# A change to a kernel

A Trainium2 kernel in Tile. Each change is traced through the code before it is run; then its result is given, and at the end why.

## The inputs

From the reference program:

~~~python
kernel_name = 'mk_sandwich_d1_jaxref_r4_4a7449'
_drawn_inputs = setup_inputs
def setup_inputs(seed: int=0):
    np.random.seed(seed)
    _w = jnp.asarray
    def _L0_attn_setup():
        import jax, jax.numpy as jnp
        import numpy as np
        import math
        HIDDEN = 512
        NUM_HEADS = 16
        HEAD_SIZE = HIDDEN // NUM_HEADS
        BATCH = 2
        SEQ = 512
        key = jax.random.key(seed)
        k_x, k_wq, k_bq, k_wo, k_bo = jax.random.split(key, 5)
        scale_in = 1.0 / math.sqrt(HIDDEN)
        return {'x': jax.random.normal(k_x, (BATCH, SEQ, HIDDEN), dtype=jnp.float32), 'Wqkv': jax.random.normal(k_wq, (HIDDEN, 3 * HIDDEN), dtype=jnp.float32) * scale_in, 'bqkv': jax.random.normal(k_bq, (3 * HIDDEN,), dtype=jnp.float32) * 0.01, 'Wo': jax.random.normal(k_wo, (HIDDEN, HIDDEN), dtype=jnp.float32) * scale_in, 'bo': jax.random.normal(k_bo, (HIDDEN,), dtype=jnp.float32) * 0.01}
    _L0_attn_in = _L0_attn_setup()
    def _L0_ffn_setup():
        import jax, jax.numpy as jnp
        import numpy as np
        ZERO_POINT = 128.0
        def _dequant(wq, scale):
            return (wq.astype(jnp.float32) - ZERO_POINT) * scale[:, None]
        key = jax.random.key(seed)
        ks = jax.random.split(key, 7)
        H, I = (512, 2048)
        B, S = (2, 512)
        hidden_state = jax.random.normal(ks[0], (B, S, H), dtype=jnp.float32)
        gate_w = jax.random.randint(ks[1], (I, H), 0, 64, dtype=jnp.int32)
        up_w = jax.random.randint(ks[2], (I, H), 0, 64, dtype=jnp.int32)
        down_w = jax.random.randint(ks[3], (H, I), 0, 64, dtype=jnp.int32)
        gate_scale = jax.random.uniform(ks[4], (I,), dtype=jnp.float32) * 0.02
        up_scale = jax.random.uniform(ks[5], (I,), dtype=jnp.float32) * 0.02
        down_scale = jax.random.uniform(ks[6], (H,), dtype=jnp.float32) * 0.02
        return {'hidden_state': hidden_state, 'gate_w': gate_w, 'gate_scale': gate_scale, 'up_w': up_w, 'up_scale': up_scale, 'down_w': down_w, 'down_scale': down_scale}
    _L0_ffn_in = _L0_ffn_setup()
    _d = {'L0_attn_x': _L0_attn_in['x'], 'L0_attn_Wqkv': _L0_attn_in['Wqkv'], 'L0_attn_bqkv': _L0_attn_in['bqkv'], 'L0_attn_Wo': _L0_attn_in['Wo'], 'L0_attn_bo': _L0_attn_in['bo'], 'L0_ffn_gate_w': _L0_ffn_in['gate_w'], 'L0_ffn_gate_scale': _L0_ffn_in['gate_scale'], 'L0_ffn_up_w': _L0_ffn_in['up_w'], 'L0_ffn_up_scale': _L0_ffn_in['up_scale'], 'L0_ffn_down_w': _L0_ffn_in['down_w'], 'L0_ffn_down_scale': _L0_ffn_in['down_scale']}
    _x0 = _d['L0_attn_x']
    _d['L0_attn_x'] = jax.random.normal(jax.random.fold_in(jax.random.key(seed), 1), (4, 1024, 512), dtype=_x0.dtype)
    del _x0
    return _d
def setup_inputs(seed=0):
    import zlib
    import numpy as np
    out = dict(_drawn_inputs(seed))
    spreads = {}
    factors = {}
    for name, (base, spread) in spreads.items():
        noise = np.random.default_rng([zlib.crc32(name.encode()), seed]).standard_normal(out[name].shape)
        drawn = base * np.exp(spread * noise) if base else spread * noise
        out[name] = jnp.asarray(drawn.astype(out[name].dtype))
    for name, factor in factors.items():
        out[name] = (out[name] * factor).astype(out[name].dtype)
    return out
~~~

## The kernel

This version passes the check below.

~~~python
import math
from contextlib import ExitStack
import concourse.bass as bass
import concourse.tile as tile
from concourse import mybir
from concourse.bass import ts
from concourse.masks import make_identity
from concourse._compat import with_exitstack
F32 = mybir.dt.float32
F32R = mybir.dt.float32r
BF16 = mybir.dt.bfloat16
I32 = mybir.dt.int32
AF = mybir.ActivationFunctionType
ALU = mybir.AluOpType
AX = mybir.AxisListType
P = 128
MASKED = -10000.0
ZERO_POINT = 128.0
EPS = 1e-5
EXACT = 4096.0 - ZERO_POINT
@with_exitstack
def tile_attn_ffn_sandwich(
    ctx: ExitStack,
    tc: tile.TileContext,
    x: bass.AP,
    wqkv: bass.AP,
    bqkv: bass.AP,
    wo: bass.AP,
    bo: bass.AP,
    gate_wt: bass.AP,
    gate_s: bass.AP,
    up_wt: bass.AP,
    up_s: bass.AP,
    down_wt: bass.AP,
    down_s: bass.AP,
    out: bass.AP,
):
    nc = tc.nc
    B, S, H = x.shape
    I = gate_wt.shape[1]
    HC = H // P
    D = 32
    HPB = P // D
    NJ = S // P
    NT = B * NJ
    IC = I // P
    GT = 4
    RSQ = 1.0 / math.sqrt(D)
    IB = 256
    pre = {}
    keep = ctx.enter_context(tc.tile_pool(name="keep", bufs=1))
    dram = ctx.enter_context(
        tc.tile_pool(name="between", bufs=1, space=bass.MemoryType.DRAM)
    )
    x2 = dram.tile([B, S, H], F32, tag="x2", name="x2")
    x3 = dram.tile([B, S, H], F32, tag="x3", name="x3")
    ident = keep.tile([P, P], F32, tag="ident", name="ident")
    make_identity(nc, ident)
    minus_half = keep.tile([P, 1], F32, tag="minus_half", name="minus_half")
    nc.gpsimd.memset(minus_half, -0.5)
    def mean_rstd(pool, tiles, name):
        n = len(tiles)
        mv = pool.tile([P, n, 2], F32, tag="mv", name=f"mv_{name}")
        for i, t in enumerate(tiles):
            st = pool.tile([P, 6], F32, tag="st", name=f"st_{name}_{i}")
            nc.vector.bn_stats(st, t)
            nc.vector.bn_aggr(mv[:, i, :], st)
        rs = pool.tile([P, n], F32, tag="rs", name=f"rs_{name}")
        nc.gpsimd.tensor_scalar_add(rs, mv[:, :, 1], EPS)
        nc.gpsimd.tensor_tensor(
            mv[:, :, 1], rs, minus_half.to_broadcast((P, n)), ALU.pow
        )
        return mv
    def normalized(dst, src, mv, i):
        nc.vector.tensor_scalar(
            dst, src, mv[:, i, 0:1], mv[:, i, 1:2], ALU.subtract, ALU.mult
        )
    def turned_load(dst, src):
        for k in range(4):
            nc.sync.dma_start(
                dst[k * 32 : (k + 1) * 32].rearrange("i c (a r) -> i c a r", r=32),
                src.rearrange("(a i) (c k r) -> k i c a r", i=32, k=4, r=32)[k],
            )
    def weight_blocks(k):
        return (
            gate_wt.rearrange("(c p) i -> p c i", p=P)[:, :, ts(k, IB)],
            up_wt.rearrange("(c p) i -> p c i", p=P)[:, :, ts(k, IB)],
            down_wt.rearrange("(k p) h -> p k h", p=P)[:, ts(k, IB // P), :],
        )
    with ExitStack() as actx:
        pctx = actx.enter_context(ExitStack())
        wproj = pctx.enter_context(tc.tile_pool(name="a_proj", bufs=1))
        pxn = pctx.enter_context(tc.tile_pool(name="a_xn", bufs=3))
        def right(name, bufs):
            return actx.enter_context(tc.tile_pool(name=name, bufs=bufs, side="right"))
        e1, e2, e3, p4 = right("a_e1", 1), right("a_e2", 2), right("a_e3", 3), right("a_4", 4)
        cpool = right("a_w", 1)
        p1, p2, p3 = right("a_1", 1), right("a_2", 2), right("a_3", 3)
        ppt = right("a_pt", 3)
        ps_st = actx.enter_context(
            tc.tile_pool(name="a_st", bufs=1, space=bass.MemoryType.PSUM)
        )
        ps_big = actx.enter_context(
            tc.tile_pool(name="a_big", bufs=2, space=bass.MemoryType.PSUM)
        )
        ps_acc = actx.enter_context(
            tc.tile_pool(name="a_acc", bufs=1, space=bass.MemoryType.PSUM)
        )
        ps_own = actx.enter_context(
            tc.tile_pool(name="a_own", bufs=1, space=bass.MemoryType.PSUM)
        )
        wsrc = wqkv.rearrange("(c p) n -> p c n", p=P)
        w_in = {}
        def load_w(hb, parts):
            for which in parts:
                t = wproj.tile([P, HC, P], F32, tag=f"w{which}{hb}", name=f"w{which}{hb}")
                o = which * H + hb * P
                nc.scalar.dma_start(t, wsrc[:, :, o : o + P])
                w_in[which, hb] = t
        wo_sb = cpool.tile([P, HC, H], F32, tag="wo", name="wo_sb")
        b_sb = cpool.tile([P, 3 * HC], F32, tag="b_in", name="b_sb")
        bo_sb = e1.tile([P, H], F32, tag="bo", name="bo_sb")
        nc.scalar.dma_start(b_sb, bqkv)
        load_w(0, range(2))
        rest = [lambda: load_w(0, [2])]
        for hb in range(1, HC):
            rest += [lambda hb=hb, k=k: load_w(hb, [k]) for k in range(3)]
        rest += [
            lambda: nc.scalar.dma_start(wo_sb, wo.rearrange("(c p) n -> p c n", p=P)),
            lambda: nc.scalar.dma_start(bo_sb, bo.to_broadcast((P, H))),
        ]
        bq_sb = cpool.tile([P, HC], F32, tag="bq", name="bq_sb")
        nc.vector.tensor_scalar_mul(bq_sb, b_sb[:, :HC], RSQ)
        ident_bf = cpool.tile([P, P], BF16, tag="ident_bf", name="ident_bf")
        nc.vector.tensor_copy(ident_bf, ident)
        bound = cpool.tile([P, P], F32, tag="bound", name="bound")
        nc.gpsimd.memset(bound, 3.0e38)
        nc.gpsimd.affine_select(
            out=bound, in_=bound, compare_op=ALU.is_ge, fill=MASKED, base=0,
            pattern=[[-1, P]], channel_multiplier=1,
        )
        zero = cpool.tile([P, 1], F32, tag="zero", name="zero")
        nc.gpsimd.memset(zero, 0.0)
        masked = cpool.tile([P, 1], F32, tag="masked", name="masked")
        nc.gpsimd.memset(masked, MASKED)
        ones = cpool.tile([P, D], F32, tag="ones", name="ones")
        nc.gpsimd.memset(ones, 1.0)
        ones_bf = cpool.tile([P, P], BF16, tag="ones_bf", name="ones_bf")
        nc.gpsimd.memset(ones_bf, 1.0)
        sel = cpool.tile([P, P], BF16, tag="sel", name="sel")
        nc.gpsimd.memset(sel, 0.0)
        for h in range(HPB):
            nc.gpsimd.memset(sel[h * D : h * D + 3, h * D : (h + 1) * D], 1.0)
        behind = e1.tile([P, S], F32, tag="behind", name="behind")
        nc.gpsimd.iota(
            behind, pattern=[[-1, S]], base=S - 1, channel_multiplier=0,
            allow_small_or_imprecise_dtypes=True,
        )
        vl = e1.tile([P, S + 1], F32, tag="vl", name="vl")
        nc.gpsimd.memset(vl[:, S : S + 1], 0.0)
        least = [
            cpool.tile([P, 4, HPB], F32, tag=f"least{g}", name=f"least{g}")
            for g in range(S // 512)
        ]
        for g, t in enumerate(least):
            nc.gpsimd.memset(t, -MASKED)
        nc.gpsimd.affine_select(
            out=least[-1], in_=least[-1], compare_op=ALU.is_gt, fill=3.0e38,
            base=4 * P - 1, pattern=[[-P, 4], [0, HPB]], channel_multiplier=-1,
        )
        left = cpool.tile([P, 4, HPB, D], F32, tag="left", name="left")
        nc.gpsimd.memset(left, 0.0)
        upper = left.bitcast(BF16)[:, :, :, 1::2]
        blocks = [
            src[r * P : (r + 1) * P, k * 512 : (k + 1) * 512]
            for src in (gate_wt, up_wt, down_wt)
            for r in range(src.shape[0] // P)
            for k in range(src.shape[1] // 512)
        ]
        fits = keep.tile([1, 1], I32, tag="fits", name="fits")
        greatest = keep.tile([P, len(blocks)], F32, tag="greatest", name="greatest")
        v_turned = dram.tile([B, HC, 2, P, 512], F32, tag="v_turned", name="v_turned")
        actx.enter_context(
            tc.manual_schedule(
                engines={
                    mybir.EngineType.PE, mybir.EngineType.Activation,
                    mybir.EngineType.DVE, mybir.EngineType.Pool, mybir.EngineType.SP,
                }
            )
        )
        G = S // 512
        steps = [(b, hb, g) for b in range(B) for hb in range(HC) for g in range(G)]
        at = {}
        n_periods = 0
        for step in steps:
            at[step] = n_periods
            n_periods += 4 * (step[2] + 1)
        direct = steps[-2:]
        WAIT = 1
        LEAD = 12
        state = {"p": -LEAD}
        begun = []
        def begin(ahead, f):
            begun.append((state["p"] + ahead, f))
        def begin_due():
            for t, f in [w for w in begun if w[0] <= state["p"]]:
                begun.remove((t, f))
                f()
        later = []
        def beside(shape, name, dtype=F32):
            state["banks"] = state.get("banks", 0) + 1
            first = state.get("first", False) and not state.get("last")
            state["first"] = False
            pool, tag = (ps_own, "own") if first else (ps_big, "big")
            return pool.tile(shape, dtype, tag=tag, name=name)
        def by_columns(out, pairs):
            for c, (lhsT, rhs) in enumerate(pairs):
                for k in range(P // D):
                    nc.tensor.matmul(
                        out[k * D : (k + 1) * D, :],
                        lhsT=lhsT[:, k * D : (k + 1) * D],
                        rhs=rhs,
                        start=(c == 0),
                        stop=(c == len(pairs) - 1),
                    )
        def maxima(step, jj, k, halves, alone=False):
            b, hb, g = step
            if ("nm", step) not in state:
                state["nm", step] = e3.tile(
                    [P, 2, 4, HPB], F32, tag="nm", name=f"nm_{b}_{hb}_{g}"
                )
            nm = state["nm", step]
            qT, kT = state["q", b, hb], state["k", b, hb]
            j = 4 * g + jj
            n = min((j + 1) * P - 512 * k, 512)
            for u in halves:
                pool, tag = (ps_st, "st") if alone and u else (ps_big, "big")
                sc = pool.tile(
                    [P, 2, 512], F32, tag=tag,
                    name=f"sc_{b}_{hb}_{j}_{k}_{u}",
                )
                for h in (2 * u, 2 * u + 1):
                    nc.tensor.matmul(
                        sc[:, h % 2, :n],
                        lhsT=qT[h * D : (h + 1) * D, ts(j, P)],
                        rhs=kT[h * D : (h + 1) * D, 512 * k : 512 * k + n],
                        start=True,
                        stop=True,
                    )
                if k == g:
                    nc.vector.tensor_tensor(
                        sc[:, :, n - P : n], sc[:, :, n - P : n],
                        bound.unsqueeze(1).to_broadcast((P, 2, P)), ALU.min,
                    )
                nc.vector.tensor_reduce(
                    nm[:, k, jj, 2 * u : 2 * u + 2], sc[:, :, :n], AX.X, ALU.max, negate=True
                )
        def shift_parts(step):
            g = step[2]
            nm = state["nm", step]
            m = nm[:, 0]
            if g:
                nc.vector.tensor_tensor(m, m, nm[:, 1], ALU.min)
            nc.vector.tensor_tensor(left[:, :, :, 0], m, least[g], ALU.min)
            for k in range(2):
                nc.vector.tensor_tensor(
                    left[:, :, :, k + 1], left[:, :, :, k], upper[:, :, :, k], ALU.subtract
                )
        def shift_rows(step):
            b, hb, g = step
            pm = beside([P, 4, P], f"pm_{b}_{hb}_{g}", BF16)
            for jj in range(4):
                nc.tensor.transpose(
                    pm[:, jj, :], upper[:, jj].rearrange("p h d -> p (h d)"), ident_bf
                )
            mT = p2.tile([P, 512], BF16, tag="mT", name=f"mT_{b}_{hb}_{g}")
            nc.scalar.copy(mT, pm.rearrange("p j n -> p (j n)"))
            state["mT", step] = mT
        def masked_part(step):
            b, hb, g = step
            mT = state["mT", step]
            pb = beside([P, 512], f"pb_{b}_{hb}_{g}")
            nc.tensor.matmul(pb, lhsT=sel, rhs=mT, start=True, stop=True)
            t1 = e2.tile([P, 512], F32, tag="t1", name=f"t1_{b}_{hb}_{g}")
            nc.scalar.activation(t1, pb, AF.Exp, bias=masked)
            t2 = e2.tile([P, 512], F32, tag="t2", name=f"t2_{b}_{hb}_{g}")
            def counts():
                if g == G - 1:
                    nc.gpsimd.memset(t1[:, 511:512], 0.0)
                nc.gpsimd.tensor_tensor(t2, behind[:, ts(g, 512)], t1, ALU.mult)
            def sums():
                nc.gpsimd.tensor_tensor(t1, t1, vl[:, 512 * g + 1 : 512 * g + 513], ALU.mult)
            def shared():
                sums()
                emitted["shared", step] = state["p"]
            later[:0] = (counts, shared)
            state["extra", step] = t1, t2
        def weights(step, c, halves):
            b, hb, g = step
            qT, kT, mT = state["q", b, hb], state["k", b, hb], state["mT", step]
            q0 = max(c * P, 512 * g)
            n = 512 * (g + 1) - q0
            st = {}
            for u in halves:
                pool, tag = (ps_big, "big") if u and len(halves) > 1 else (ps_st, "st")
                st[u] = pool.tile([P, 2, 512], F32, tag=tag, name=f"st_{b}_{hb}_{g}_{c}_{u}")
            heads = [h for u in halves for h in (2 * u, 2 * u + 1)]
            for h in heads:
                nc.tensor.matmul(
                    st[h // 2][:, h % 2, :n],
                    lhsT=ones_bf[h * D : h * D + 3, :],
                    rhs=mT[h * D : h * D + 3, 512 - n :],
                    start=True,
                    stop=False,
                )
            for h in heads:
                nc.tensor.matmul(
                    st[h // 2][:, h % 2, :n],
                    lhsT=kT[h * D : (h + 1) * D, ts(c, P)],
                    rhs=qT[h * D : (h + 1) * D, q0 : q0 + n],
                    start=False,
                    stop=True,
                )
            if ("pT", step, c) not in state:
                to_sum = c == 0
                state["pT", step, c] = (e2 if to_sum else ppt).tile(
                    [P, HPB, 512], F32, tag="sum" if to_sum else "pT", name=f"pT_{b}_{hb}_{g}_{c}"
                )
                if to_sum:
                    state["sum", step] = state["pT", step, c]
            for u in halves:
                pT = state["pT", step, c][:, 2 * u : 2 * u + 2, :]
                nc.scalar.activation(pT[:, :, :n], st[u][:, :, :n], AF.Exp)
                if c >= 4 * g:
                    nc.gpsimd.affine_select(
                        out=pT[:, :, :P], in_=pT[:, :, :P], compare_op=ALU.is_ge, fill=0.0,
                        base=0, pattern=[[0, 2], [1, P]], channel_multiplier=-1,
                    )
        def width(step, c):
            return 512 * (step[2] + 1) - max(c * P, 512 * step[2])
        def values(step, c):
            b, hb, g = step
            v, pT, n = state["vt", b, hb], state["pT", step, c], width(step, c)
            if c == 0:
                state["po"] = ps_acc.tile([P, 512], F32, tag="po", name=f"po_{b}_{hb}_{g}")
            if step in direct:
                if c == 0:
                    state["pd"] = ps_own.tile([P, 512], F32, tag="own", name=f"pd_{b}_{hb}_{g}")
                sums(state["pd"], pT, n, c == 0, c == 4 * g + 3)
            for h in range(HPB):
                nc.tensor.matmul(
                    state["po"][h * D : (h + 1) * D, 512 - n :],
                    lhsT=v[:, c, h * D : (h + 1) * D],
                    rhs=pT[:, h, :n],
                    start=(c == 0),
                    stop=(c == 4 * g + 3),
                )
        def sums(pd, pT, n, start=True, stop=True):
            for h in range(HPB):
                nc.tensor.matmul(
                    pd[h * D : (h + 1) * D, 512 - n :],
                    lhsT=ones,
                    rhs=pT[:, h, :n],
                    start=start,
                    stop=stop,
                )
        def add_up(step, c, wide):
            if c == 0 or c == 4 * step[2] + 3 or step in direct or wide != (c <= 4 * step[2]):
                return
            n = width(step, c)
            for k in range(0, HPB, 2):
                total, pT = (t[:, k : k + 2] for t in (state["sum", step], state["pT", step, c]))
                if wide:
                    nc.gpsimd.dma_start(total, pT, accum_op=ALU.add)
                else:
                    nc.gpsimd.tensor_tensor(
                        total[:, :, 512 - n :], total[:, :, 512 - n :], pT[:, :, :n], ALU.add
                    )
        def finish(step):
            b, hb, g = step
            if g == 0:
                state["o", b, hb] = (p2 if hb < HC - 1 else p1).tile(
                    [P, S], F32, tag=f"o{hb}", name=f"o_{b}_{hb}"
                )
            o = state["o", b, hb]
            t1, t2 = state.pop(("extra", step))
            assert ("shared", step) in emitted
            if step == steps[-1]:
                def quarter(k):
                    q, p, s = t1[:, ts(k, P)], o[:, ts(4 * g + k, P)], t2[:, ts(k, P)]
                    nc.vector.tensor_tensor(s, state["pd"][:, ts(k, P)], s, ALU.add)
                    nc.vector.reciprocal(s, s)
                    nc.vector.tensor_tensor(q, state["po"][:, ts(k, P)], q, ALU.add)
                    nc.vector.tensor_tensor(p, q, s, ALU.mult)
                quarter(0)
                for k in range(1, 4):
                    state["quarter", b, 4 * g + k - 1] = lambda k=k: quarter(k)
                return
            nc.vector.tensor_tensor(t1, state["po"], t1, ALU.add)
            state["quotients", step] = t1, t2
            if step in direct:
                quotients(step)
        def quotients(step):
            b, hb, g = step
            o = state["o", b, hb]
            t1, t2 = state.pop(("quotients", step))
            if step in direct:
                pd = state["pd"]
            else:
                pd = beside([P, 512], f"pd_{b}_{hb}_{g}")
                sums(pd, state.pop(("sum", step)), 512, True, False)
                sums(pd, state["pT", step, 4 * g + 3], P, False, True)
            nc.vector.tensor_tensor(t2, pd, t2, ALU.add)
            def divide(k):
                if k < 4:
                    nc.vector.reciprocal(t2[:, ts(k, P)], t2[:, ts(k, P)])
                if k > 0:
                    q = ts(k - 1, P)
                    nc.gpsimd.tensor_tensor(
                        o[:, ts(4 * g + k - 1, P)], t1[:, q], t2[:, q], ALU.mult
                    )
            for k in range(5):
                later.append(lambda k=k: divide(k))
        def ln_load(b, j):
            xr = e3.tile([P, H], F32, tag="xr", name=f"xr_{b}_{j}")
            nc.sync.dma_start(xr, x[b, j * P : (j + 1) * P, :])
            state["xr", b, j] = xr
        def ln_stats(b, j):
            state["mv", b, j] = mean_rstd(p4, [state["xr", b, j]], f"a{b}_{j}")
        def ln_norm(b, j):
            xn = e2.tile([P, H], F32, tag="xn", name=f"xn_{b}_{j}")
            normalized(xn, state.pop(("xr", b, j)), state.pop(("mv", b, j)), 0)
            state["xn", b, j] = xn
        def ln_turn(b, j):
            half, i = divmod(j, NJ // 2)
            if i == 0:
                state["xnT", b, half] = pxn.tile(
                    [P, HC, S // 2], F32, tag="xnT", name=f"xnT_{b}_{half}"
                )
            xn = state.pop(("xn", b, j))
            pt = beside([P, HC, P], f"xt_{b}_{j}")
            for c in range(HC):
                nc.tensor.transpose(pt[:, c, :], xn[:, ts(c, P)], ident)
            nc.scalar.copy(state["xnT", b, half][:, :, ts(i, P)], pt)
        def project(b, hb, which, q):
            xnT = state["xnT", b, q // 2]
            name = "qkv"[which], b, hb
            if name not in state:
                state[name] = (p3 if which < 2 else p1).tile(
                    [P, S], F32, tag=f"in{which}", name=f"in_{b}_{hb}_{which}"
                )
            pq = beside([P, 256], f"pq_{b}_{hb}_{which}_{q}")
            by_columns(
                pq, [(w_in[which, hb][:, c, :], xnT[:, c, ts(q % 2, 256)]) for c in range(HC)]
            )
            t = state[name][:, ts(q, 256)]
            if which == 0:
                nc.scalar.activation(t, pq, AF.Identity, bias=bq_sb[:, hb : hb + 1], scale=RSQ)
            else:
                bias = b_sb[:, which * HC + hb : which * HC + hb + 1]
                nc.scalar.activation(t, pq, AF.Identity, bias=bias)
        def turn_v(b, hb, half):
            if half == 0:
                state["vt", b, hb] = p2.tile([P, NJ, P], F32, tag="vt", name=f"vt_{b}_{hb}")
            vt = state["vt", b, hb][:, 4 * half : 4 * half + 4, :]
            nc.vector.transpose(
                vt, state["v", b, hb][:, ts(half, 512)].rearrange("p (c n) -> p c n", n=P)
            )
            kept = v_turned[b, hb, half]
            def back():
                for k in range(4):
                    nc.sync.dma_start(
                        vt[k * D : (k + 1) * D].rearrange("i c (h d) -> i c h d", d=D),
                        kept.rearrange("(h i) (c k d) -> k i c h d", i=D, k=4, d=D)[k],
                    )
            begin(1, lambda: nc.sync.dma_start(kept.rearrange("p (c n) -> p c n", n=P), vt))
            begin(2, back)
        def later_v(b, hb):
            nc.vector.tensor_tensor_scan(
                vl[:, S - 1 :: -1], state.pop(("v", b, hb))[:, ::-1],
                zero.to_broadcast((P, S)), 0.0, ALU.add, ALU.add,
            )
        def project_out(b, j, half):
            if half == 0:
                state.pop("keep_rows", lambda: None)()
                xo = e2.tile([P, H], F32, tag="xo", name=f"xo_{b}_{j}")
                nc.sync.dma_start(xo, x[b, j * P : (j + 1) * P, :])
                state["y"] = e2.tile([P, H], F32, tag="y", name=f"y_{b}_{j}"), xo
            y, xo = state["y"]
            py = beside([P, 256], f"py_{b}_{j}_{half}")
            by_columns(
                py, [(state["o", b, c][:, ts(j, P)], wo_sb[:, c, ts(half, 256)]) for c in range(HC)]
            )
            nc.vector.tensor_tensor(y[:, ts(half, 256)], py, bo_sb[:, ts(half, 256)], ALU.add)
            if half == 0 and ("quarter", b, j) in state:
                state.pop(("quarter", b, j))()
            if half == 1:
                if ("ymv", b, j - 1) in state:
                    store_out(b, j - 1)
                state["rows at", b, j] = state["p"]
                state["ymv", b, j] = mean_rstd(p4, [y], f"o{b}_{j}"), y, xo
        def store_out(b, j):
            mv, y, xo = state.pop(("ymv", b, j))
            normalized(y, y, mv, 0)
            nc.gpsimd.tensor_tensor(xo, xo, y, ALU.add)
            def keep_rows():
                if state.pop(("kept", b, j), None):
                    nc.sync.dma_start(x2[b, j * P : (j + 1) * P, :], xo)
            state["kept", b, j] = True
            state["keep_rows"] = keep_rows
            if state["p"] < n_periods - 2:
                begin(1, keep_rows)
            else:
                keep_rows()
        def look_load(n):
            if n < len(blocks):
                state["look", n] = e1.tile([P, 512], I32, tag="look", name=f"look_{n}")
                nc.sync.dma_start(state["look", n], blocks[n])
        def look(n):
            nc.vector.tensor_reduce(
                greatest[:, n : n + 1], state.pop(("look", n)), AX.X, ALU.max,
                apply_absolute_value=True,
            )
            begin(1, lambda: look_load(n + 1))
        def load_raw(k, what, place):
            shape = [P, IB // P, H] if what == "d" else [P, HC, IB]
            t = pre["stage"].tile(shape, I32, tag=f"raw_{place}", name=f"raw_{what}{k}")
            nc.sync.dma_start(t, weight_blocks(k)["gud".index(what)])
            return t
        def ffn_begin():
            pctx.close()
            pool = ctx.enter_context(tc.tile_pool(name="pre", bufs=1))
            tiles = {
                "gs": [P, IC], "us": [P, IC], "ds": [P, H], "rows": [P, GT, H],
                "hi": [P, HC, GT * P], "lo": [P, HC, GT * P],
                "g": [P, HC, IB], "u": [P, HC, IB], "d": [P, IB // P, H],
            }
            for k, shape in tiles.items():
                dtype = F32 if k in ("gs", "us", "ds", "rows") else F32R
                pre[k] = pool.tile(shape, dtype, tag=f"pre_{k}", name=f"pre_{k}")
            pre["stage"] = ctx.enter_context(tc.tile_pool(name="pre_raw", bufs=1))
            for i in range(GT):
                nc.sync.dma_start(pre["rows"][:, i, :], x2[0, i * P : (i + 1) * P, :])
            pre["raw"] = [load_raw(0, "g", 0), load_raw(0, "u", 1)]
            nc.sync.dma_start(pre["gs"], gate_s)
            nc.sync.dma_start(pre["us"], up_s)
            nc.sync.dma_start(pre["ds"], down_s.to_broadcast((P, H)))
        def ffn_stage(i):
            if i < GT:
                state["mv2", i] = mean_rstd(p4, [pre["rows"][:, i, :]], f"f{i}")
            if i > 1:
                xn = state.pop(("xn2", i - 2))
                pt = beside([P, HC, P], f"xt2_{i - 2}")
                for c in range(HC):
                    nc.tensor.transpose(pt[:, c, :], xn[:, ts(c, P)], ident)
                hi, lo = (pre[k][:, :, ts(i - 2, P)] for k in ("hi", "lo"))
                nc.scalar.copy(hi, pt)
                nc.vector.tensor_tensor(lo, pt, hi, ALU.subtract)
            if 0 < i <= GT:
                xn = e2.tile([P, H], F32, tag="xn", name=f"xn2_{i - 1}")
                normalized(xn, pre["rows"][:, i - 1, :], state.pop(("mv2", i - 1)), 0)
                state["xn2", i - 1] = xn
            if i < 3:
                k = "gud"[i]
                nc.vector.tensor_scalar_add(pre[k], pre["raw"].pop(0), -ZERO_POINT)
                pre["raw"].append(load_raw(*((0, "d", 0), (1, "u", 1), (1, "g", 0))[i]))
            if i == 3:
                pre["raw"].reverse()
        def check_weights():
            pf = beside([P, P], "pf")
            most = p4.tile([P, 1], F32, tag="most", name="most")
            nc.vector.tensor_reduce(most, greatest, AX.X, ALU.max)
            nc.tensor.transpose(pf[:1, :], most, ident)
            top = p4.tile([1, 1], F32, tag="top", name="top")
            nc.vector.tensor_reduce(top, pf[:1, :], AX.X, ALU.max)
            nc.vector.tensor_scalar(fits, top, EXACT, None, ALU.is_le)
        FULL = 1.75
        lanes = {k: [] for k in ("qk", "v", "out")}
        whole = {k: [] for k in ("rows", "ln", "turn", "scan")}
        emitted = {}
        def put(lane, cost, due, ready, f, *args):
            lane.append((cost, due, ready, f, args))
        def count(what):
            emitted[what] = emitted.get(what, 0) + 1
        def in_piece(b, hb, which, q):
            project(b, hb, which, q)
            count(("v" if which == 2 else "qk", b, hb))
        def ln_stage(b, j):
            if j < NJ:
                ln_load(b, j)
            if 0 <= j - 1 < NJ:
                ln_stats(b, j - 1)
            if 0 <= j - 2 < NJ:
                ln_norm(b, j - 2)
            if 0 <= j - 3 < NJ:
                ln_turn(b, j - 3)
            count(("ln", b))
        def normed(b, q):
            return emitted.get(("ln", b), 0) >= NJ // 2 * (q // 2 + 1) + 3
        def turn_piece(b, hb, half):
            turn_v(b, hb, half)
            if half:
                free = emitted.get(("shared", steps[steps.index((b, hb, 0)) - 1]), -99) + 2
                put(whole["scan"], 0, at[b, hb, 0] - 1, lambda p: p >= free, later_v, b, hb)
        NQ = S // 256
        for b in range(B):
            here, after = at[b, 0, 0], at[b, 0, 0] + n_periods // B
            for j in range(NJ + 3):
                put(whole["ln"], 0, here - 24,
                    lambda p, b=b, j=j, t=here - 46: p >= t and (
                        j - 3 < NJ // 2 or b == 0 or emitted.get(("v", b - 1, HC - 1), 0) >= 2
                    ),
                    ln_stage, b, j)
            for hb in range(HC):
                i = at[b, hb, 0]
                for q in range(NQ):
                    for which in range(2):
                        put(lanes["qk"], FULL, i - LEAD - 1 + (4 if q >= NQ // 2 else 0),
                            lambda p, b=b, i=i, q=q: p >= i - 24 and normed(b, q),
                            in_piece, b, hb, which, q)
                early = 2 if (b, hb) == (B - 1, HC - 1) else 0
                for q in range(NQ):
                    put(lanes["v"], FULL, i - 5 - 2 * early,
                        lambda p, b=b, i=i - early, q=q: p >= i - 11 and normed(b, q),
                        in_piece, b, hb, 2, q)
                for half in range(2):
                    put(whole["turn"], 0, i - 2,
                        lambda p, b=b, hb=hb, half=half, n=NQ // 2 * (half + 1):
                            emitted.get(("v", b, hb), 0) >= n
                            and (not half or at[b, hb, 0] == 0
                                 or ("shared", steps[steps.index((b, hb, 0)) - 1]) in emitted),
                        turn_piece, b, hb, half)
            for j in range(NJ):
                for half in range(2):
                    due = after + 39
                    put(lanes["out"], FULL, min(due, n_periods - 1 if j < 4 else n_periods + 9),
                        lambda p, t=after - 4 + WAIT if j < 4 else after + 4 + WAIT: p >= t,
                        project_out, b, j, half)
            put(lanes["out"], 0.1, due + 1,
                lambda p, b=b: state.get(("rows at", b, NJ - 1), p) < p, store_out, b, NJ - 1)
        def heads(of, p):
            return sorted(
                (lane[0][1], k) for k, lane in of.items() if lane and lane[0][2](p)
            )
        def piece(lane):
            cost, due, ready, f, args = lane.pop(0)
            f(*args)
            return cost
        spare = [0.0]
        def rate(p):
            may = sorted(w[:2][::-1] for lane in lanes.values() for w in lane if w[2](p))
            got = total = 0.0
            for due, cost in may:
                total += cost
                got = max(got, total / max(due + 1 - p, 1))
            if p < at[1, 0, 0] - 4:
                return got
            left = sum(w[0] for lane in lanes.values() for w in lane if w[1] < n_periods)
            return max(got, left / max(n_periods - p, 1))
        def fill(p, most):
            while most > 0:
                ahead = heads(lanes, p)
                if not ahead:
                    spare[0] = min(spare[0], FULL)
                    return
                due, k = ahead[0]
                if spare[0] < lanes[k][0][0] / 2 and due > p:
                    return
                spare[0] -= piece(lanes[k])
                state["filled"] = p
                most -= 1
        def fill_whole(p):
            ahead = sorted(heads(whole, p), key=lambda h: h[1] not in ("rows", "scan"))
            banks = state.get("banks", 0)
            if ahead:
                piece(whole[ahead[0][1]])
            return state.get("banks", 0) > banks
        while emitted.get(("ln", 0)) != NJ + 3:
            piece(whole["ln"])
            if emitted["ln", 0] >= NJ:
                rest.pop(0)()
            turned = emitted["ln", 0] - 3
            if turned > 0 and turned % 2 == 0:
                for _ in range(2):
                    piece(lanes["qk"])
        assert emitted["qk", 0, 0] == 2 * NQ
        units = []
        for step in steps:
            g = step[2]
            units += [(step, jj, 0) for jj in range(4) if g]
            units += [(step, jj, g) for jj in (3, 2, 1, 0)]
        tiles = [(step, c) for step in steps for c in range(4 * (step[2] + 1))]
        ends = {at[step] + 4 * (step[2] + 1) + WAIT: step for step in steps[:-2]}
        looks = iter(range(len(blocks)))
        look_load(0)
        for p in range(-LEAD, n_periods + 1):
            unit = units[p + LEAD] if p + LEAD < len(units) else None
            now = tiles[p] if 0 <= p < n_periods else None
            before = tiles[p - 1] if p >= 1 else None
            spare[0] = max(spare[0], -FULL / 2) + rate(p)
            if rest:
                rest.pop(0)()
            state["last"] = bool(before) and before[0] in direct
            state["p"] = p
            begin_due()
            if before:
                add_up(*before, wide=True)
            for u in range(2):
                state["first"] = True
                if now and (unit or u == 0):
                    weights(*now, [u] if unit else range(2))
                if unit and now:
                    maxima(*unit, [1 - u])
                elif unit and u == 0:
                    maxima(*unit, range(2), alone=True)
                if before and u == 1:
                    add_up(*before, wide=False)
                if later:
                    later.pop(0)()
                if u == 1 and p in ends:
                    quotients(ends[p])
                if u == 0:
                    narrow = unit and now and now[1] - 4 * now[0][2] > 1
                    if before and not narrow:
                        values(*before)
                        if before[1] == 4 * before[0][2] + 3:
                            finish(before[0])
                    if not fill_whole(p) and (
                        not now or now[1] - 4 * now[0][2] > 1 or spare[0] > 1.5 * FULL
                    ):
                        fill(p, 1)
                if narrow and u == (state.get("filled") == p):
                    values(*before)
                    narrow = False
            if unit and unit[1:] == (0, unit[0][2]):
                shift_parts(unit[0])
                put(whole["rows"], 0, p, lambda q, p=p: q > p + 1, shift_rows, unit[0])
            if now and now[1] == 1:
                put(whole["rows"], 0, p + 1, lambda q, p=p: q > p, masked_part, now[0])
            if p < 0 and state.get("filled") != p:
                spare[0] = max(spare[0], FULL / 2)
            if unit and now and now[1] - 4 * now[0][2] > 1 and state.get("filled") != p:
                spare[0] = max(spare[0], FULL / 2)
            fill(p, 9)
            if p >= 0 and p % 3 == 0:
                n = next(looks, None)
                if n is not None:
                    look(n)
            if p > at[B - 1, HC - 1, 0] - LEAD and not pre and not (lanes["qk"] or lanes["v"]):
                ffn_begin()
                for i in range(GT + 2):
                    put(whole["ln"], 0, n_periods, lambda q, t=p + 3 + i: q >= t, ffn_stage, i)
                put(whole["ln"], 0, n_periods, lambda q: True, check_weights)
        for k in ("rows", "ln", "turn", "scan"):
            assert not whole[k], (k, len(whole[k]))
        while later:
            later.pop(0)()
        assert next(looks, None) is None and pre
        state["p"] = n_periods + 9
        begin_due()
        while lanes["out"]:
            piece(lanes["out"])
        assert not begun
        assert not any(lanes.values()), lanes
    def ffn(exact):
        MM = F32R if exact else F32
        with ExitStack() as fctx:
            fctx.enter_context(
                tc.manual_schedule(
                    engines={
                        mybir.EngineType.PE, mybir.EngineType.Activation,
                        mybir.EngineType.DVE, mybir.EngineType.Pool,
                    }
                )
            )
            def pool(name, bufs, **kw):
                return fctx.enter_context(
                    tc.tile_pool(name=name, bufs=bufs, reuse_waits="tile", **kw)
                )
            wpool = pool("f_w", 1)
            p1 = pool("f_1", 1)
            p3 = pool("f_3", 3)
            p2 = pool("f_2", 2)
            p4 = pool("f_4", 4)
            spool = pool("f_stage", 3)
            e1 = pool("f_e", 1)
            ps_acc = pool("f_acc", 1, space=bass.MemoryType.PSUM)
            ps_gu = pool("f_gu", 4, space=bass.MemoryType.PSUM)
            gs_sb, us_sb, ds_sb = pre["gs"], pre["us"], pre["ds"]
            gw, uw, dw = [], [], []
            def load_blocks(k):
                shapes = [P, HC, IB], [P, HC, IB], [P, IB // P, H]
                given = (pre["raw"] if k == 1 else [None] * 2) + [None]
                for blocks, what, src, shape, raw in zip(
                    (gw, uw, dw), "gud", weight_blocks(k), shapes, given
                ):
                    if raw is None:
                        raw = spool.tile(shape, I32, tag="raw", name=f"raw_{what}{k}")
                        nc.sync.dma_start(raw, src)
                    w = wpool.tile(shape, MM, tag=f"{what}{k}", name=f"{what}{k}")
                    nc.vector.tensor_scalar_add(w, raw, -ZERO_POINT)
                    blocks.append(w)
            rows, means, xns, normed = {}, {}, {}, {}
            def load_rows(t0):
                b, j = divmod(t0, NJ)
                t = pre["rows"]
                if t0 // GT % 2:
                    t = p1.tile([P, GT, H], F32, tag="x2", name=f"x2_{t0}")
                rows[t0] = [t[:, i, :] for i in range(GT)]
                for i, row in enumerate(rows[t0]):
                    nc.sync.dma_start(row, x2[b, (j + i) * P : (j + i + 1) * P, :])
            def layernorm_means(t0, tiles):
                mv = mean_rstd(p4, [rows[t0][i] for i in tiles], f"f{t0 + tiles[0]}")
                for k, i in enumerate(tiles):
                    means[t0 + i] = mv, k
            def layernorm_tile(t0, i):
                if i == 0:
                    if exact and t0 // GT % 2 == 0:
                        normed[t0] = [pre["hi"], pre["lo"]]
                    else:
                        normed[t0] = [
                            (p1 if exact else p2).tile(
                                [P, HC, GT * P], MM, tag=f"xnT2{k}", name=f"xnT2{k}_{t0}"
                            )
                            for k in range(1 + exact)
                        ]
                xn = p2.tile([P, H], F32, tag="xn2", name=f"xn2_{t0 + i}")
                normalized(xn, rows[t0][i], *means[t0 + i])
                b, j = divmod(t0 + i, NJ)
                kept = x3[b, j * P : (j + 1) * P, :]
                nc.sync.dma_start(kept, xn)
                xr = p2.tile([P, HC, P], F32, tag="xr2", name=f"xr2_{t0 + i}")
                turned_load(xr, kept)
                xns[t0 + i] = xr
            def layernorm_turn(t0, i):
                xr = xns.pop(t0 + i)
                pt = e1.tile([P, HC, P], F32, tag="pt2", name=f"xt2_{t0 + i}")
                nc.vector.transpose(pt, xr)
                parts = [t[:, :, ts(i, P)] for t in normed[t0]]
                nc.scalar.copy(parts[0], pt)
                if exact:
                    nc.vector.tensor_tensor(parts[1], pt, parts[0], ALU.subtract)
            def gate_up(t0, i):
                pg = ps_gu.tile([P, 512], F32, tag="gu", name=f"pg_{t0}_{i}")
                pu = ps_gu.tile([P, 512], F32, tag="gu", name=f"pu_{t0}_{i}")
                xnT = normed[t0]
                for dst, w in ((pg, gw), (pu, uw)):
                    for c in range(HC):
                        for k, part in enumerate(xnT):
                            nc.tensor.matmul(
                                dst,
                                lhsT=w[i * P // IB][:, c, ts(i % (IB // P), P)],
                                rhs=part[:, c, :],
                                start=(c == 0 and k == 0),
                                stop=(c == HC - 1 and k == len(xnT) - 1),
                            )
                s = p2.tile([P, 512], F32, tag="s", name=f"s_{t0}_{i}")
                nc.scalar.activation(s, pg, AF.Silu, scale=gs_sb[:, i : i + 1])
                h = (p2 if exact else p3).tile([P, 512], F32, tag="h", name=f"h_{t0}_{i}")
                nc.vector.scalar_tensor_tensor(
                    h, pu, us_sb[:, i : i + 1], s, ALU.mult, ALU.mult
                )
                if not exact:
                    return [h]
                parts = [
                    p3.tile([P, 512], F32R, tag=f"h{k}", name=f"h{k}_{t0}_{i}")
                    for k in range(2)
                ]
                nc.scalar.copy(parts[0], h)
                nc.vector.tensor_tensor(parts[1], h, parts[0], ALU.subtract)
                return parts
            acc = {}
            def down(t0, i, h, tiles=range(GT)):
                if i == 0:
                    acc[t0] = [
                        ps_acc.tile([P, H], F32, tag=f"acc{t}", name=f"acc_{t0}_{t}")
                        for t in range(GT)
                    ]
                for t in tiles:
                    for k, part in enumerate(h):
                        nc.tensor.matmul(
                            acc[t0][t],
                            lhsT=part[:, ts(t, P)],
                            rhs=dw[i * P // IB][:, i % (IB // P), :],
                            start=(i == 0 and k == 0),
                            stop=(i == IC - 1 and k == len(h) - 1),
                        )
            def empty(t0, i):
                if i == 0:
                    out_y[t0] = e1.tile([P, GT, H], F32, tag="y2", name=f"y2_{t0}"), {}
                nc.vector.tensor_tensor(out_y[t0][0][:, i, :], acc[t0][i], ds_sb, ALU.mult)
            def measure(t0, i):
                y, mv = out_y[t0]
                mv[i] = mean_rstd(p4, [y[:, i, :]], f"y{t0 + i}")
            def store(t0, i, last=False):
                y, mv = out_y[t0]
                b, j = divmod(t0 + i, NJ)
                normalized(y[:, i, :], y[:, i, :], mv[i], 0)
                add = nc.vector if last else nc.gpsimd
                add.tensor_tensor(y[:, i, :], y[:, i, :], rows[t0][i], ALU.add)
                nc.sync.dma_start(out[b, j * P : (j + 1) * P, :], y[:, i, :])
            out_y = {}
            if exact:
                for blocks, k in (gw, "g"), (uw, "u"), (dw, "d"):
                    blocks.append(pre[k])
                rows[0] = [pre["rows"][:, i, :] for i in range(GT)]
                normed[0] = [pre["hi"], pre["lo"]]
            else:
                load_rows(0)
                layernorm_means(0, range(GT))
                for i in range(GT):
                    layernorm_tile(0, i)
                    layernorm_turn(0, i)
                load_blocks(0)
            kept = []
            for t0 in range(0, NT, GT):
                for i in range(IC):
                    kept.append((t0, i, gate_up(t0, i)))
                    if t0 == 0 and i % 2 == 0 and i < IC - 2:
                        load_blocks(i // 2 + 1)
                    was, nxt = t0 - GT, t0 + GT
                    if was >= 0 and 1 <= i <= 2:
                        for t in (2 * i - 2, 2 * i - 1):
                            measure(was, t)
                    if was >= 0 and 2 <= i <= 5:
                        store(was, i - 2)
                    if nxt < NT and i == 5:
                        load_rows(nxt)
                    if nxt < NT and i == 7:
                        layernorm_means(nxt, range(GT))
                    if nxt < NT and 0 <= i - 10 < GT:
                        layernorm_turn(nxt, i - 10)
                    if nxt < NT and 0 <= i - 8 < GT:
                        layernorm_tile(nxt, i - 8)
                    if len(kept) > 1 and (nxt < NT or i < IC - 2):
                        done = kept.pop(0)
                        down(*done)
                        if done[1] == IC - 1:
                            for t in range(GT):
                                empty(done[0], t)
            t0 = NT - GT
            for t in range(GT + 1):
                if t < GT:
                    for step in kept[:-1]:
                        down(*step, [t])
                if t > 0:
                    down(*kept[-1], [t - 1])
                    if t > 1:
                        empty(t0, t - 2)
                        measure(t0, t - 2)
                    if t > 2:
                        store(t0, t - 3)
            empty(t0, GT - 1)
            measure(t0, GT - 1)
            store(t0, GT - 2, last=True)
            store(t0, GT - 1, last=True)
    all_fit = nc.values_load(fits, min_val=0, max_val=1)
    with tc.If(all_fit == 1) as branch:
        ffn(True)
    with branch.Else():
        ffn(False)
def kernel(**inputs):
    import numpy as np
    import concourse.bacc as bacc
    from concourse.bass_utils import run_bass_kernel_spmd
    a = {k: np.asarray(v) for k, v in inputs.items()}
    x = a["L0_attn_x"]
    columns = lambda v: np.ascontiguousarray(v.reshape(-1, P).T)
    row = lambda v: np.ascontiguousarray(v.reshape(1, -1))
    given = {
        "x": x,
        "wqkv": a["L0_attn_Wqkv"],
        "bqkv": columns(a["L0_attn_bqkv"]),
        "wo": a["L0_attn_Wo"],
        "bo": row(a["L0_attn_bo"]),
        "gate_wt": np.ascontiguousarray(a["L0_ffn_gate_w"].T),
        "gate_s": columns(a["L0_ffn_gate_scale"]),
        "up_wt": np.ascontiguousarray(a["L0_ffn_up_w"].T),
        "up_s": columns(a["L0_ffn_up_scale"]),
        "down_wt": np.ascontiguousarray(a["L0_ffn_down_w"].T),
        "down_s": row(a["L0_ffn_down_scale"]),
    }
    nc = bacc.Bacc("TRN2", target_bir_lowering=False, num_devices=1)
    arrays, args = {}, []
    for name, v in given.items():
        v = np.ascontiguousarray(v)
        arrays[f"in_{name}"] = v
        args.append(
            nc.dram_tensor(f"in_{name}", v.shape, mybir.dt.from_np(v.dtype), kind="ExternalInput").ap()
        )
    args.append(nc.dram_tensor("out_0", x.shape, F32, kind="ExternalOutput").ap())
    with tile.TileContext(nc) as tc:
        tile_attn_ffn_sandwich(tc, *args)
    r = run_bass_kernel_spmd(nc, [arrays], core_ids=[0])
    return r.results[0]["out_0"]
~~~

## The check

Each version is built for the chip and then run in the instruction-level simulator with its race detector on. The run must end, and the outputs must be finite and agree with the reference within bounds. A version can fail by a data race, a semaphore race, a deadlock, NaN or inf, wrong values, a read of memory that it has not written, or a refusal by the build. The simulator fills memory that was never written with NaN and refuses most reads of bytes that still belong to an earlier tile. Tile gives a tile its slot at its first write; tiles of one tag take their slots in the order in which the code first writes them, while other ready work may be reordered; a deadlock over slots is found when the kernel is built.

## Change 1, to the kernel above

~~~diff
--- before.py
+++ after.py
@@ -476,10 +476,17 @@
             begin(1, lambda: nc.sync.dma_start(kept.rearrange("p (c n) -> p c n", n=P), vt))
             begin(2, back)
         def later_v(b, hb):
+            v, n = state.pop(("v", b, hb)), S // 2
             nc.vector.tensor_tensor_scan(
-                vl[:, S - 1 :: -1], state.pop(("v", b, hb))[:, ::-1],
-                zero.to_broadcast((P, S)), 0.0, ALU.add, ALU.add,
+                vl[:, S - 1 : n - 1 : -1], v[:, S - 1 : n - 1 : -1],
+                zero.to_broadcast((P, n)), 0.0, ALU.add, ALU.add,
             )
+            later[:0] = [
+                lambda: nc.vector.tensor_tensor_scan(
+                    vl[:, n - 1 :: -1], v[:, n - 1 :: -1],
+                    zero.to_broadcast((P, n)), vl[:, n : n + 1], ALU.add, ALU.add,
+                )
+            ]
         def project_out(b, j, half):
             if half == 0:
                 state.pop("keep_rows", lambda: None)()
~~~

### Trace

1. The diff has one hunk, in `later_v`.
   - `v, n = state.pop(("v", b, hb)), S // 2` pops the same tile (pool `p1`, tag `in2`, one slot); n = 512.
   - The first scan covers columns 1023..512 of `vl` and `v`, with start value 0.0.
   - The second scan is put at the front of `later`. It covers columns 511..0, with start value `vl[:, n : n + 1]`.
   - No PSUM bank, tag or explicit semaphore changes.

2. Slices. `S - 1 : n - 1 : -1` gives 1023 down to 512, which is 512 elements. `n - 1 :: -1` gives 511 down to 0, also 512. `zero.to_broadcast((P, n))` is [128, 512]. Every column 0..1023 is written once, and column 1024 keeps the memset 0. Negative steps already appear in the replaced call. All operands are fp32 SBUF tiles starting at partition 0, so the two SBUF inputs share a quadrant.

3. Is the carry right? The first scan's last output is column 512, the sum of v[512..1023]. The second starts from it and adds v[511], v[510], and so on. The fp32 additions come in the old order, so values are unchanged. The Trainium skill warns that a [P,1] value made by one Vector instruction and read as a scalar by the next is stale without a semaphore. Here both are accesses to tile `vl`, a tracked read-after-write, so a wait is generated. Manual scheduling fixes order and does not remove dependencies.

4. When does the second half run? Scans run only from `fill_whole(p)`, called in the main loop at u == 0 after that half's `later.pop(0)()`. `fill_whole` pops one piece per period, so `masked_part` cannot push ahead in the same period. The pop at u == 1 is unconditional when `later` is nonempty. The second scan is therefore written in the same period.

5. Can the next `v` be first written between the halves? With one `in2` slot, that would leave a read behind a waiting write, which can deadlock. After the scan, `fill(p, 1)` may run in u == 0, since a scan uses no bank. An ordinary next `v` is ready at `i - 11`, one period after at[b,hb,0], because each hb takes 4 + 8 = 12 periods. The exception is `early = 2` for (1,3): ready at at[1,3,0] - 13 = at[1,2,0] - 1.

6. Scan time for (1,2), with i = at[1,2,0]. `masked_part` of (1,1,1) runs at i - 6. `counts` pops at u == 1, and `shared` at i - 5, u == 0. So `free` is i - 3. The four `v` pieces are due at i - 5, so they are written by the end of that period. The turns follow at i - 4 and i - 3 at the latest, and the scan at i - 2. Row pieces fall at i + 1, i + 2, i + 5 and i + 6, modulo 12, outside the window. The LN pieces of batch 1 finished long before. The second half is in at i - 2, u == 1, and the next `v` starts at i - 1: one period of margin.

7. First trip: for (0,0) the predecessor index wraps to `steps[-1]`, so `free` is -97. The `v` pieces are due at -5, the scan falls by about -2, and the next `v` starts at p = 1. For (1,0), at 48, LN pieces start at 2 and wait for `v` of (0,3), due 31; they finish by the mid thirties, before the turns.

8. Readers of `vl`. `sums` for (b,hb,0) is queued by `masked_part` at i + 2, after both scans; g = 1 reads `vl[:, 513:1025]`, still later. The preceding `sums` was written at least two periods earlier, and its Pool read against the DVE write is a tracked write-after-read on `vl`.

9. Does the front insertion delay divisions past `project_out`? For (0,3,0), with at = 36, quotients append five divides at 41. Pops: divide 0 at 42 u0, counts 42 u1, shared 43 u0, divide 1 at 43 u1, divides 2 and 3 at 44, divide 4 at 45 u0. Output pieces become ready at 45 = 48 - 4 + 1, and the (1,0) scan at 43 + 2 = 45, after that u0 pop. No divide is displaced. For (0,3,0) the two-slot `t1`/`t2` tiles keep their release times for the same reason. The `assert` on `shared` in `finish` is met, since counts and shared go to the front themselves.

10. Closure: `v` and `n` are locals of each `later_v` call, so the lambda holds the right tile. The list is drained before the loop ends, as (1,3)'s scan comes well before the last period.

11. Forecast: the riskiest access is the delayed read of `v` in its only slot. The unconditional u == 1 pop, before the next `v` at i - 1 or later, closes it. The remaining risk is the builder's acceptance of an AP as the scan's start value. A pass is expected.

Verdict before the run: it passes the check (chance of passing: 87 in 100).

### Result

The version passed the check.

## Why change 1 passed

A near version deadlocked:

~~~text
DeadlockException: Deadlock detected!
Tile look_15_3298 (needed by I-3299, InstDMACopy from kernel.py::525) is waiting for a slot of tag 'look' of pool 'a_e1' (bufs=1); all of that tag's slots are held by look_14_3129.
Tile in_1_0_2_3162 (needed by I-3180, InstActivation from kernel.py::461) is waiting for a slot of tag 'in2' of pool 'a_1' (bufs=1); all of that tag's slots are held by in_0_3_2_2444.
Tile pm_1_0_0_3198 (needed by I-3199, InstMatmult from kernel.py::273) is waiting for a slot of tag 'own' of pool 'a_own' (bufs=1); all of that tag's slots are held by pq_1_0_2_0_3163.
[cut]
~~~

From that version to this one:

~~~diff
--- before.py
+++ after.py
@@ -477,15 +477,15 @@
             begin(2, back)
         def later_v(b, hb):
-            v, n = state.pop(("v", b, hb)), S // 4
-            def part(k):
-                a, e = k * n, (k + 1) * n
-                nc.vector.tensor_tensor_scan(
-                    vl[:, e - 1 : (a - 1 if a else None) : -1],
-                    v[:, e - 1 : (a - 1 if a else None) : -1],
-                    zero.to_broadcast((P, n)), vl[:, e : e + 1] if k < 3 else 0.0,
-                    ALU.add, ALU.add,
-                )
-            for k in (3, 2, 1, 0):
-                later.append(lambda k=k: part(k))
+            v, n = state.pop(("v", b, hb)), S // 2
+            nc.vector.tensor_tensor_scan(
+                vl[:, S - 1 : n - 1 : -1], v[:, S - 1 : n - 1 : -1],
+                zero.to_broadcast((P, n)), 0.0, ALU.add, ALU.add,
+            )
+            later[:0] = [
+                lambda: nc.vector.tensor_tensor_scan(
+                    vl[:, n - 1 :: -1], v[:, n - 1 :: -1],
+                    zero.to_broadcast((P, n)), vl[:, n : n + 1], ALU.add, ALU.add,
+                )
+            ]
         def project_out(b, j, half):
             if half == 0:
~~~

The fragile place is the single `in2` slot: both halves of the scan read `v`, so the second must be issued before the next `v` is written. `later[:0] = [...]` puts it first, and the unconditional `later.pop(0)()` at u == 1 issues it in the scan's own period. The carry through `vl[:, n : n + 1]` keeps the sums, and Tile tracks that dependency.

The near version used `later.append` for four parts, behind queued divides, and `later[:0] = (counts, shared)` could step ahead of them. In its message `in_1_0_2_3162` waits on `in_0_3_2_2444`: the next `v` was written in program order before the last scan part of (0,3). The remaining cycle is likely this: I-3180 cannot empty `pq_1_0_2_0`, so `pm_1_0_0` lacks the `own` slot. PE stops there, and DVE work needing it sits ahead of the missing scan part. `look_15` is stuck behind that too.

The deciding rule, that a slot is freed only after its tile's last reader and engines keep written order here, comes from the code (`bufs=1`, `manual_schedule`) and the message.

On a chip. No chip run of this version is shown, and a pass in the simulator leaves that open.

The trace in hindsight. The forecast was right; steps 4 and 5 decided it, finding the slot and the u == 1 pop.

Steps 5 and 10 are false on "(1,3)": B is 4, so the early case and last scan are (3,3); step 6's (1,2), (1,1,1) and batch 1 should be (3,2), (3,1,1) and batch 3.

Step 7 stops short at (0,3), where the near version failed. Followed through the printed rules, two `v` pieces are out by 29 and the fourth at 31, LN stages take 31 to 34, the turns 35 and 36, a row piece 37 and the scan 38. The next `v` is ready from 37 and is held to 40 only by `qk` pieces due at 39. Step 11's "before the next `v` at i - 1 or later" does not cover this.

Step 9 tests only (0,3,0), so its "No divide is displaced" is too wide: the second half of the scan at 38 takes the u == 1 pop and moves divide 1 of (0,2,1) to 39. Step 8's i + 2 is i + 3 there, since that scan goes ahead of `masked_part`, but the reads still follow both halves.

The pass settles acceptance of the AP start value.

To carry over. When a read of a single-slot tile is deferred through a work queue, check for every iteration, batch boundaries included, that the last deferred read is issued before the next tile of that tag is written; queue position decides it.
